# Second-layer normalisation chain divided between the vector and GpSimd engines, with alternating output buffers

A Trainium2 kernel in raw Bass, reviewed for correctness before it was run.

## The reference

~~~python
import numpy as np
import jax
import jax.numpy as jnp
def _softmax(x, axis=-1):
    return jax.nn.softmax(x, axis=axis)
def _gelu(x):
    return jax.nn.gelu(x, approximate=True)
def _silu(x):
    return jax.nn.silu(x)
def _sigmoid(x):
    return jax.nn.sigmoid(x)
def _layernorm(x, axis=-1, eps=1e-05):
    m = jnp.mean(x, axis=axis, keepdims=True)
    v = jnp.var(x, axis=axis, keepdims=True)
    return (x - m) / jnp.sqrt(v + eps)
def _scatter_add(tgt, idx, src, axis=0):
    return tgt.at[idx].add(src)
def _segment_sum(src, seg, n):
    return jax.ops.segment_sum(src, seg, n)
kernel_name = 'mk_adj_resnorm_d2_adj_r2_8fed75'
def setup_inputs(seed: int=0):
    np.random.seed(seed)
    _w = jnp.asarray
    def _rec_inputs():
        import jax
        import jax.numpy as jnp
        _gk = jax.random.key(seed)
        x = -0.0005207 + 1.001 * jax.random.normal(jax.random.fold_in(_gk, 1), (8192, 128), jnp.float32)
        _a = jax.random.bernoulli(jax.random.fold_in(_gk, 2), 0.000976562, (8192, 8192))
        _a = jnp.logical_or(_a, jnp.eye(8192, dtype=bool))
        _af = _a.astype(jnp.float32)
        _af = _af * jax.random.uniform(jax.random.fold_in(_gk, 3), (8192, 8192), jnp.float32, 0.05, 1)
        adj = _af
        return (x, adj)
    x, adj = _rec_inputs()
    def _L0_gnn_setup():
        import jax, jax.numpy as jnp
        import numpy as np
        IN_DIM = 128
        OUT_DIM = 128
        N = 8192
        key = jax.random.key(seed)
        k_x, k_adj, k_w, k_b = jax.random.split(key, 4)
        x = jax.random.normal(k_x, (N, IN_DIM), dtype=jnp.float32)
        adj = jax.random.uniform(k_adj, (N, N), dtype=jnp.float32)
        bound = 1.0 / np.sqrt(2 * IN_DIM)
        W = jax.random.uniform(k_w, (OUT_DIM, 2 * IN_DIM), dtype=jnp.float32, minval=-bound, maxval=bound)
        b = jax.random.uniform(k_b, (OUT_DIM,), dtype=jnp.float32, minval=-bound, maxval=bound)
        return {'x': x, 'adj': adj, 'W': W, 'b': b}
    _L0_gnn_all = _L0_gnn_setup()
    _L0_gnn_in = {k: v for k, v in _L0_gnn_all.items() if k in ('W', 'b')}
    del _L0_gnn_all
    def _L1_gnn_setup():
        import jax, jax.numpy as jnp
        import numpy as np
        ALPHA = 0.1
        N, F = (8192, 128)
        key = jax.random.key(seed)
        k1, k2, k3 = jax.random.split(key, 3)
        x = jax.random.normal(k1, (N, F), dtype=jnp.float32)
        adj = jax.random.uniform(k2, (N, N), dtype=jnp.float32)
        h = jax.random.normal(k3, (N, F), dtype=jnp.float32)
        return {'x': x, 'adj': adj, 'h': h}
    _L1_gnn_all = _L1_gnn_setup()
    _L1_gnn_in = {k: v for k, v in _L1_gnn_all.items() if k in ('h',)}
    del _L1_gnn_all
    return {'x': x, 'adj': adj, 'L0_gnn_W': _L0_gnn_in['W'], 'L0_gnn_b': _L0_gnn_in['b'], 'L1_gnn_h': _L1_gnn_in['h']}
def reference(x, adj, L0_gnn_W, L0_gnn_b, L1_gnn_h):
    import jax
    import jax.numpy as jnp
    def _L0_gnn_ref(x, adj, W, b):
        import jax, jax.numpy as jnp
        import numpy as np
        IN_DIM = 128
        OUT_DIM = 128
        N = 8192
        h_N = jnp.matmul(adj, x)
        h_cat = jnp.concatenate([x, h_N], axis=-1)
        out = jnp.maximum(jnp.einsum('nd,od->no', h_cat, W) + b, 0.0)
        return out
    def _L1_gnn_ref(x, adj, h):
        import jax, jax.numpy as jnp
        import numpy as np
        ALPHA = 0.1
        N, F = (8192, 128)
        return (1.0 - ALPHA) * (adj @ x) + ALPHA * h
    x = _layernorm(x + _L0_gnn_ref(x, adj, L0_gnn_W, L0_gnn_b), axis=-1)
    x = _layernorm(x + _L1_gnn_ref(x, adj, L1_gnn_h), axis=-1)
    return x
_drawn_inputs = setup_inputs
def setup_inputs(seed=0):
    import zlib
    import numpy as np
    out = dict(_drawn_inputs(seed))
    spreads = {}
    factors = {}
    for name, (base, spread) in spreads.items():
        noise = np.random.default_rng([zlib.crc32(name.encode()), seed]).standard_normal(out[name].shape)
        drawn = base * np.exp(spread * noise) if base else spread * noise
        out[name] = jnp.asarray(drawn.astype(out[name].dtype))
    for name, factor in factors.items():
        out[name] = (out[name] * factor).astype(out[name].dtype)
    return out
~~~

## The kernel before

This version passed the check below.

~~~python
from contextlib import ExitStack
import concourse.bass as bass
from concourse import mybir
F32 = mybir.dt.float32
F32R = mybir.dt.float32r
ALU = mybir.AluOpType
ACT = mybir.ActivationFunctionType
P = 128
NODES = 8192
FEAT = 128
GROUP = 512
GROUPS = NODES // GROUP
SUPERS = 8
PER_SUPER = GROUPS // SUPERS
LAG = GROUPS // 2
LAG_SUPER = SUPERS // 2
BLOCKS = GROUP // P
TILES = GROUPS
UNIT = 2 * GROUP
RAW_SLOTS = 4
SPLIT_SLOTS = 4
CHUNKS = 4
EPS = 1e-5
ALPHA = 0.1
CHAIN = 10
def second_pass_tiles(sup):
    return list(range((sup + LAG_SUPER if sup < LAG_SUPER else sup) * PER_SUPER, TILES))
class Body:
    def __init__(self, layer, sup, n, prev):
        self.layer, self.sup, self.n, self.prev = layer, sup, n, prev
        first = sup * PER_SUPER
        self.shared, self.extra = [], []
        if layer == 0:
            self.g = n
            own = list(range(first, TILES))
            self.shared = list(range(first))
            if sup < LAG_SUPER:
                self.base = n * (2 * TILES)
                self.stores = n
            else:
                self.extra = list(range(first - LAG, first))
                self.base = n * (2 * TILES + 2 * LAG) + (-LAG * 2 * LAG)
                self.stores = n * 2 + -LAG
        else:
            self.g = n - GROUPS
            own = second_pass_tiles(sup)
            before = PASS1_UNITS + sum(PER_SUPER * 2 * len(second_pass_tiles(s)) for s in range(sup))
            self.base = n * (2 * len(own)) + (before - (GROUPS + first) * 2 * len(own))
        self.tiles = ([("own", j) for j in own[:-2]] + [("shared", j) for j in self.shared[:-2]]
                      + [("extra", j) for j in self.extra] + [("shared", j) for j in self.shared[-2:]]
                      + [("own", j) for j in own[-2:]])
        self.units = 2 * len(self.tiles)
        self.after_extra = self.units - 8
        self.after_shared = self.units - 4
        self.late = layer == 1 and sup > 0
        if layer == 1:
            self.first2 = (self.base - PASS1_UNITS) // 2
    def slot(self, t):
        return t % RAW_SLOTS if self.layer == 0 else RING[(self.first2 + t) % len(RING)]
    def loaded(self, t):
        if self.layer == 0:
            return self.base * (16 // (2 * RAW_SLOTS)) + 16 * (t // RAW_SLOTS + 2)
        rounds = (self.first2 + t) // len(RING) + 1
        if self.slot(t) >= RAW_SLOTS:
            return 16 * rounds
        return 16 * (1 + PASS1_UNITS // (2 * RAW_SLOTS) + rounds)
PASS1_UNITS = GROUPS * 2 * TILES + (GROUPS - LAG) * 2 * LAG
UNITS = PASS1_UNITS + sum(PER_SUPER * 2 * len(second_pass_tiles(s)) for s in range(SUPERS))
RING = [4, 5, 6, 7, 8, 9, 0, 1, 10, 2, 3, 11]
def turns(eng, run, last_apart=False):
    for n in range(PER_SUPER):
        run(Body(0, 0, n, 0 if n else None))
    for sup in range(1, SUPERS - 1 if last_apart else SUPERS):
        with eng.Fori(sup * PER_SUPER, (sup + 1) * PER_SUPER) as n:
            run(Body(0, sup, n, 0))
    if last_apart:
        for n in range(GROUPS - PER_SUPER, GROUPS):
            run(Body(0, SUPERS - 1, n, 0))
    for n in range(GROUPS, 2 * GROUPS):
        run(Body(1, (n - GROUPS) // PER_SUPER, n, 1 if n > GROUPS else 0))
def positive(value):
    return not isinstance(value, int) or value > 0
def resnorm_kernel(nc, xp, xt, at, w, bias, ht, out, partial):
    ctx = ExitStack()
    with ctx:
        def sb(name, shape, dt=F32):
            return ctx.enter_context(nc.sbuf_tensor(name, shape, dt))
        def sem(name):
            return ctx.enter_context(nc.semaphore(name))
        y1 = sb("y1", [P, NODES], F32R)
        y2 = sb("y2", [P, NODES], F32R)
        y1f, y2f = (t[:, :].bitcast(F32) for t in (y1, y2))
        raw = sb("raw", [P, RAW_SLOTS, 2 * UNIT])
        a1 = sb("a1", [P, SPLIT_SLOTS, UNIT], F32R)
        a2 = sb("a2", [P, SPLIT_SLOTS, UNIT], F32R)
        a1f = a1[:, :, :].bitcast(F32)
        wt = sb("wt", [P, 2, FEAT])
        biasb = sb("biasb", [P, FEAT])
        side = sb("side", [P, GROUP])
        ident = side[:, :P]
        hT = sb("hT", [P, GROUP])
        sumT = sb("sumT", [P, GROUP])
        part = sb("part", [P, GROUP])
        xs = sb("xs", [P, GROUP])
        res = sb("res", [P, GROUP])
        nrm = sb("nrm", [P, GROUP])
        stats = sb("stats", [P, BLOCKS, 6])
        small = sb("small", [P, 13, BLOCKS])
        (msum, mdif, m2, mean, within, between, var, root, inv, half, root2, rstd, shift) = (
            small[:, k, :] for k in range(13))
        with nc.sbuf_tensor("xparts", [P, GROUPS, 2, GROUP], F32R) as xparts:
            pass
        spare = sb("spare", [P, GROUPS // 2, 2 * UNIT])
        xf = xparts[:, :, :, :].bitcast(F32)
        xflat = xf.rearrange("p g h c -> p (g h c)")
        acc = ctx.enter_context(nc.psum_tensor("acc", [P, 2 * GROUP], F32))
        acc2 = ctx.enter_context(nc.psum_tensor("acc2", [P, GROUP], F32))
        acc1 = ctx.enter_context(nc.psum_tensor("acc1", [P, GROUP], F32))
        z = ctx.enter_context(nc.psum_tensor("z", [P, GROUP], F32))
        const_loaded = sem("const_loaded")
        ident_zero = sem("ident_zero")
        ident_ready = sem("ident_ready")
        slot_loaded = [sem(f"slot_loaded{k}") for k in range(len(RING))]
        x1_ready = sem("x1_ready")
        x2_ready = sem("x2_ready")
        a1_ready = sem("a1_ready")
        a2_ready = sem("a2_ready")
        units_used = sem("units_used")
        xt_loaded = sem("xt_loaded")
        h_loaded = sem("h_loaded")
        xs_ready = sem("xs_ready")
        sum0_ready = sem("sum0_ready")
        sum1_ready = sem("sum1_ready")
        z_ready = sem("z_ready")
        chain = sem("chain")
        biased = sem("biased")
        root_ready = sem("root_ready")
        norm_ready = sem("norm_ready")
        y1_ready = sem("y1_ready")
        y2_ready = sem("y2_ready")
        part_ready = sem("part_ready")
        part_stored = sem("part_stored")
        part_loaded = sem("part_loaded")
        mid_loaded = sem("mid_loaded")
        mid_added = sem("mid_added")
        mid_ready = sem("mid_ready")
        out_stored = sem("out_stored")
        block = ctx.enter_context(nc.Block())
        def half_of(slot, half_):
            cols = slice(half_ * UNIT, (half_ + 1) * UNIT)
            return raw[:, slot, cols] if slot < RAW_SLOTS else spare[:, slot - RAW_SLOTS, cols]
        def chunk(tile, c, part_):
            return tile[:, c * (GROUPS // CHUNKS):(c + 1) * (GROUPS // CHUNKS), part_, :]
        def blocks(tile):
            return tile[:, :].rearrange("p (b f) -> p b f", b=BLOCKS)
        @block.sync
        def _(sp):
            for c in range(CHUNKS):
                sp.dma_start(raw[:, c, :], xp[c]).then_inc(slot_loaded[c], 16)
            ahead = [(g - GROUPS, j) for g in range(GROUPS, 2 * GROUPS)
                     for _, j in Body(1, (g - GROUPS) // PER_SUPER, g, 1).tiles]
            def second_pass_load(i):
                slot = RING[i % len(RING)]
                if i >= len(RING):
                    sp.wait_ge(a2_ready, PASS1_UNITS + 2 * (i - len(RING)) + 2)
                elif slot < RAW_SLOTS:
                    sp.wait_ge(a2_ready, PASS1_UNITS - 2 * (RAW_SLOTS - slot) + 2)
                else:
                    done = last_turn.tiles.index(("own" if slot == RING[-1] else "shared", 2 * (slot - RAW_SLOTS) + 1))
                    sp.wait_ge(units_used, last_turn.base + 2 * done + 2)
                    if slot == RING[-1]:
                        sp.wait_ge(xs_ready, GROUPS)
                tile = at[ahead[i][0], ahead[i][1]]
                place = raw[:, slot, :] if slot < RAW_SLOTS else spare[:, slot - RAW_SLOTS, :]
                sp.dma_start(place, tile).then_inc(slot_loaded[slot], 16)
            last_turn = Body(0, SUPERS - 1, GROUPS - 1, 0)
            early = RING.index(0)
            def turn(b):
                if b.layer == 1:
                    for t in range(len(b.tiles)):
                        if b.first2 + t >= early:
                            second_pass_load(b.first2 + t)
                    return
                for t, (kind, j) in enumerate(b.tiles):
                    tile = at[b.n + -LAG, j] if kind == "extra" else at[b.g, j]
                    sp.lower_val(tile.offset * 4)
                    if isinstance(b.n, int) and b.n == 0 and t < RAW_SLOTS:
                        sp.wait_ge(x2_ready, t + 1)
                    else:
                        sp.wait_ge(a2_ready, b.base + (2 * t - 2 * RAW_SLOTS + 2))
                    sp.dma_start(raw[:, b.slot(t), :], tile).then_inc(slot_loaded[b.slot(t)], 16)
                    if isinstance(b.n, int) and b.n == GROUPS - 1 and t >= 7 and t % 2 == 1 and (t - 7) // 2 < early:
                        second_pass_load((t - 7) // 2)
            turns(sp, turn, last_apart=True)
        @block.scalar
        def _(act):
            for c in range(CHUNKS):
                act.wait_ge(slot_loaded[c], 16)
                act.activation(chunk(xparts, c, 0), raw[:, c, :].rearrange("p (g c) -> p g c", g=GROUPS // CHUNKS),
                               ACT.Copy).then_inc(x1_ready, 1)
            def sum0_out(n):
                act.activation(sumT[:, :], acc[:, bass.ds(n % 2 * GROUP, GROUP)], ACT.Copy).then_inc(sum0_ready, 1)
            def root_step(n):
                act.wait_ge(chain, n * CHAIN + 5)
                act.activation(root, var, ACT.Sqrt).then_inc(root_ready, 1)
            def norm_step(n, layer):
                act.wait_ge(chain, n * CHAIN + CHAIN)
                if layer == 0:
                    if positive(n):
                        act.wait_ge(y2_ready, n)
                else:
                    act.wait_ge(y2_ready, GROUPS)
                    if positive(n - GROUPS):
                        act.wait_ge(out_stored, (n - GROUPS) * 16)
                for k in range(BLOCKS):
                    last = act.activation(blocks(nrm)[:, k, :], blocks(res)[:, k, :], ACT.Identity,
                                          bias=shift[:, k:k + 1], scale=rstd[:, k:k + 1])
                last.then_inc(norm_ready, 1)
            def y1_step(n):
                act.wait_ge(norm_ready, n + 1)
                act.activation(y1[:, bass.ds(n * GROUP, GROUP)], nrm[:, :], ACT.Copy).then_inc(y1_ready, 1)
            def turn(b):
                prev = b.n + -1
                for u in range(b.units):
                    if u % 2 == 0:
                        act.wait_ge(slot_loaded[b.slot(u // 2)], b.loaded(u // 2))
                    if not (isinstance(b.n, int) and b.n == 0 and u < SPLIT_SLOTS):
                        act.wait_ge(units_used, b.base + (u - SPLIT_SLOTS + 1))
                    act.activation(a1[:, u % SPLIT_SLOTS, :], half_of(b.slot(u // 2), u % 2),
                                   ACT.Copy).then_inc(a1_ready, 1)
                    if u == 2 and b.prev == 0:
                        act.wait_ge(units_used, b.base)
                        if positive(prev):
                            act.wait_ge(z_ready, prev)
                        sum0_out(prev)
                    if b.shared and not b.extra and u == b.after_shared + 2:
                        act.wait_ge(units_used, b.base + b.after_shared)
                        act.wait_ge(part_stored, b.stores * 16)
                        act.activation(part[:, :], acc1[:, :], ACT.Copy).then_inc(part_ready, 1)
                    if b.prev == 0:
                        if u == min(13, b.units - 1):
                            root_step(prev)
                        if u == min(19, b.units - 1):
                            norm_step(prev, 0)
                        if u == min(20, b.units - 1):
                            y1_step(prev)
                    if b.late:
                        if u == 0:
                            root_step(b.n + -2)
                        if u == 3:
                            norm_step(b.n + -2, 1)
            turns(act, turn)
            for n in (2 * GROUPS - 2, 2 * GROUPS - 1):
                root_step(n)
                norm_step(n, 1)
        @block.vector
        def _(dve):
            for c in range(CHUNKS):
                dve.wait_ge(x1_ready, c + 1)
                dve.tensor_tensor(chunk(xparts, c, 1), raw[:, c, :].rearrange("p (g c) -> p g c", g=GROUPS // CHUNKS),
                                  chunk(xf, c, 0), ALU.subtract).then_inc(x2_ready, 1)
            def sum1_out(n):
                dve.wait_ge(part_loaded, (n - GROUPS) * 16 + 16)
                dve.tensor_tensor(sumT[:, :], acc[:, bass.ds(n % 2 * GROUP, GROUP)], part[:, :],
                                  ALU.add).then_inc(sum1_ready, 1)
            def steps(n, layer, late=False):
                def done(ins):
                    ins.then_inc(chain, 1)
                def wait(k):
                    dve.wait_ge(chain, n * CHAIN + k)
                def bias_step():
                    if positive(n):
                        dve.wait_ge(norm_ready, n)
                    dve.wait_ge(const_loaded, 32)
                    dve.wait_ge(z_ready, n + 1)
                    dve.tensor_tensor(blocks(res), blocks(z), biasb[:, :].unsqueeze(1).broadcast_to([P, BLOCKS, FEAT]),
                                      ALU.add).then_inc(biased, 1)
                def step1():
                    dve.wait_ge(xs_ready, n + 1)
                    if layer == 0:
                        dve.wait_ge(biased, n + 1)
                        done(dve.scalar_tensor_tensor(res[:, :], res[:, :], 0.0, xs[:, :], ALU.max, ALU.add))
                    else:
                        dve.wait_ge(norm_ready, n)
                        dve.wait_ge(z_ready, n + 1)
                        done(dve.scalar_tensor_tensor(res[:, :], z[:, :], 1.0 - ALPHA, xs[:, :], ALU.mult, ALU.add))
                def step2():
                    wait(1)
                    for k in range(BLOCKS):
                        last = dve.bn_stats(stats[:, k, :], blocks(res)[:, k, :])
                    done(last)
                def step3():
                    wait(2)
                    dve.tensor_tensor(msum, stats[:, :, 1], stats[:, :, 4], ALU.add)
                    dve.tensor_tensor(mdif, stats[:, :, 1], stats[:, :, 4], ALU.subtract)
                    done(dve.tensor_tensor(m2, stats[:, :, 2], stats[:, :, 5], ALU.add))
                def step4():
                    wait(3)
                    dve.tensor_scalar(mean, msum, 0.5, None, ALU.mult)
                    dve.tensor_scalar(within, m2, 1.0 / FEAT, EPS, ALU.mult, ALU.add)
                    done(dve.scalar_tensor_tensor(between, mdif, 0.25, mdif, ALU.mult, ALU.mult))
                def step5():
                    wait(4)
                    done(dve.tensor_tensor(var, within, between, ALU.add))
                def step6():
                    dve.wait_ge(root_ready, n + 1)
                    done(dve.reciprocal(inv, root))
                def step7():
                    wait(6)
                    done(dve.scalar_tensor_tensor(half, inv, 0.5, var, ALU.mult, ALU.mult))
                def step8():
                    wait(7)
                    done(dve.scalar_tensor_tensor(root2, root, 0.5, half, ALU.mult, ALU.add))
                def step9():
                    wait(8)
                    done(dve.reciprocal(rstd, root2))
                def step10():
                    wait(9)
                    done(dve.scalar_tensor_tensor(shift, mean, -1.0, rstd, ALU.mult, ALU.mult))
                def split_step():
                    dve.wait_ge(y1_ready, n + 1)
                    at_n = bass.ds(n * GROUP, GROUP)
                    dve.tensor_tensor(y2[:, at_n], nrm[:, :], y1f[:, at_n], ALU.subtract).then_inc(y2_ready, 1)
                if layer == 0:
                    listed = [(7, bias_step), (8, step1), (9, step2), (10, step3), (11, step4), (12, step5),
                              (14, step6), (15, step7), (16, step8), (17, step9), (18, step10), (21, split_step)]
                elif late:
                    listed = [(1, step6), (1, step7), (1, step8), (2, step9), (2, step10)]
                else:
                    listed = [(3, step1), (4, step2), (5, step3), (6, step4), (7, step5)]
                return listed
            def turn(b):
                prev = b.n + -1
                todo = steps(prev, b.prev) if b.prev is not None else []
                if b.late:
                    todo = steps(b.n + -2, 1, late=True) + todo
                for u in range(b.units):
                    dve.wait_ge(a1_ready, b.base + (u + 1))
                    dve.tensor_tensor(a2[:, u % SPLIT_SLOTS, :],
                                      half_of(b.slot(u // 2), u % 2),
                                      a1f[:, u % SPLIT_SLOTS, :], ALU.subtract).then_inc(a2_ready, 1)
                    if u == 1 and b.prev == 1:
                        dve.wait_ge(units_used, b.base)
                        dve.wait_ge(z_ready, prev)
                        sum1_out(prev)
                    if b.extra and u == b.after_extra + 1:
                        dve.wait_ge(units_used, b.base + b.after_extra)
                        dve.wait_ge(mid_loaded, (b.n - LAG) * 16 + 16)
                        dve.tensor_tensor(part[:, :], acc2[:, :], part[:, :], ALU.add).then_inc(mid_added, 1)
                    if b.extra and u == b.after_extra + 2:
                        dve.wait_ge(mid_added, b.n - (LAG - 1))
                        dve.wait_ge(h_loaded, b.n * 32 + (16 - LAG * 32))
                        dve.scalar_tensor_tensor(part[:, :], hT[:, :], ALPHA / (1.0 - ALPHA), part[:, :],
                                                 ALU.mult, ALU.add).then_inc(mid_ready, 1)
                    if b.extra and u == b.after_shared + 2:
                        dve.wait_ge(units_used, b.base + b.after_shared)
                        dve.wait_ge(h_loaded, b.n * 32 + (32 - LAG * 32))
                        dve.wait_ge(part_stored, b.stores * 16 + 16)
                        dve.scalar_tensor_tensor(part[:, :], hT[:, :], ALPHA / (1.0 - ALPHA), acc1[:, :],
                                                 ALU.mult, ALU.add).then_inc(part_ready, 1)
                    for when, step in todo:
                        if min(when, b.units - 1) == u:
                            step()
            turns(dve, turn)
            dve.wait_ge(units_used, UNITS)
            dve.wait_ge(z_ready, 2 * GROUPS - 1)
            sum1_out(2 * GROUPS - 1)
            for n, late in ((2 * GROUPS - 2, True), (2 * GROUPS - 1, False), (2 * GROUPS - 1, True)):
                for _, step in steps(n, 1, late):
                    step()
        @block.tensor
        def _(pe):
            def x_parts(step):
                cols = slice(step % BLOCKS * FEAT, (step % BLOCKS + 1) * FEAT)
                return xparts[:, step // BLOCKS, 0, cols], xparts[:, step // BLOCKS, 1, cols]
            def y_parts(step):
                cols = slice(step * FEAT, (step + 1) * FEAT)
                return y1[:, cols], y2[:, cols]
            def three(dst, parts, slot, half_, first, last):
                w1, w2 = parts
                cols = slice(half_ * GROUP, (half_ + 1) * GROUP)
                pe.matmul(dst, w1, a1[:, slot, cols], start=first, stop=False)
                pe.matmul(dst, w2, a1[:, slot, cols], start=False, stop=False)
                return pe.matmul(dst, w1, a2[:, slot, cols], start=False, stop=last)
            def epilogue(n, layer):
                if layer == 0:
                    pe.wait_ge(const_loaded, 32)
                    pe.wait_ge(xt_loaded, n * 16 + 16)
                    pe.wait_ge(sum0_ready, n + 1)
                    for k in range(BLOCKS):
                        rows = slice(k * P, (k + 1) * P)
                        pe.matmul(z[:, rows], side[:, rows], wt[:, 0, :], start=True, stop=False)
                        last = pe.matmul(z[:, rows], sumT[:, rows], wt[:, 1, :], start=False, stop=True)
                else:
                    pe.wait_ge(ident_ready, 1)
                    pe.wait_ge(sum1_ready, n - (GROUPS - 1))
                    for k in range(BLOCKS):
                        rows = slice(k * P, (k + 1) * P)
                        last = pe.transpose(z[:, rows], sumT[:, rows], ident)
                last.then_inc(z_ready, 1)
            def turn(b):
                own = acc[:, bass.ds(b.n % 2 * GROUP, GROUP)]
                for t, (kind, j) in enumerate(b.tiles):
                    if isinstance(b.n, int) and b.n == 0 and j % (TILES // CHUNKS) == 0:
                        pe.wait_ge(x2_ready, j // (TILES // CHUNKS) + 1)
                    if kind == "shared" and j == b.shared[0]:
                        pe.wait_ge(y2_ready, b.shared[-1])
                        pe.wait_ge(part_ready, b.n - 1)
                    if kind == "shared" and j == b.shared[-1]:
                        pe.wait_ge(y2_ready, len(b.shared))
                    if b.layer == 1 and isinstance(b.n, int):
                        if t == 0:
                            pe.wait_ge(y2_ready, GROUPS - 1)
                        if j == GROUPS - 1:
                            pe.wait_ge(y2_ready, GROUPS)
                    for half_ in range(2):
                        u = 2 * t + half_
                        slot = u % SPLIT_SLOTS
                        pe.wait_ge(a2_ready, b.base + (u + 1))
                        for s in range(2):
                            step = j * BLOCKS + 2 * half_ + s
                            sub = (half_, s)
                            if kind == "extra":
                                last = three(acc2[:, :], y_parts(step), slot, s,
                                             (j, sub) == (b.extra[0], (0, 0)), (j, sub) == (b.extra[-1], (1, 1)))
                                continue
                            last = three(own, x_parts(step) if b.layer == 0 else y_parts(step), slot, s,
                                         (t, sub) == (0, (0, 0)), (t, sub) == (len(b.tiles) - 1, (1, 1)))
                            if kind == "shared":
                                last = three(acc1[:, :], y_parts(step), slot, s,
                                             (j, sub) == (b.shared[0], (0, 0)), (j, sub) == (b.shared[-1], (1, 1)))
                        last.then_inc(units_used, 1)
                    if b.prev == 1 - t:
                        epilogue(b.n + -1, b.prev)
            turns(pe, turn)
            pe.wait_ge(chain, (2 * GROUPS - 2) * CHAIN + 1)
            epilogue(2 * GROUPS - 1, 1)
        @block.gpsimd
        def _(pool):
            pool.dma_start(wt[:, :, :], w).then_inc(const_loaded, 16)
            pool.dma_start(biasb[:, :], bias).then_inc(const_loaded, 16)
            pool.memset(part[:, :], 0.0).then_inc(part_ready, 1)
            pool.wait_ge(part_ready, 1)
            for g in range(PER_SUPER):
                pool.dma_start(partial[g], part[:, :]).then_inc(part_stored, 16)
            pool.wait_ge(x2_ready, CHUNKS)
            def turn(b):
                first = isinstance(b.n, int) and b.n == 0
                at_g = bass.ds(b.g * GROUP, GROUP)
                if b.layer == 0:
                    if not first:
                        pool.wait_ge(z_ready, b.n)
                    pool.dma_start(side[:, :], xt[:, at_g]).then_inc(xt_loaded, 16)
                    if b.extra:
                        pool.dma_start(hT[:, :], ht[:, bass.ds(b.n * GROUP + -LAG * GROUP, GROUP)]).then_inc(h_loaded, 16)
                        pool.wait_ge(part_stored, b.stores * 16)
                        pool.dma_start(part[:, :], partial[b.n + -LAG]).then_inc(mid_loaded, 16)
                        pool.wait_ge(mid_ready, b.n - (LAG - 1))
                    if not first:
                        pool.wait_ge(chain, b.n * CHAIN + (1 - CHAIN))
                    pool.tensor_tensor(xs[:, :], xflat[:, bass.ds(b.g * (2 * GROUP), GROUP)],
                                       xflat[:, bass.ds(b.g * (2 * GROUP) + GROUP, GROUP)], ALU.add).then_inc(xs_ready, 1)
                    if b.extra:
                        pool.dma_start(partial[b.n + -LAG], part[:, :]).then_inc(part_stored, 16)
                        pool.dma_start(hT[:, :], ht[:, at_g]).then_inc(h_loaded, 16)
                    if b.shared:
                        pool.wait_ge(part_ready, b.n)
                        pool.dma_start(partial[b.g], part[:, :]).then_inc(part_stored, 16)
                else:
                    if isinstance(b.n, int) and b.n == GROUPS:
                        pool.wait_ge(z_ready, GROUPS)
                        pool.memset(ident, 0.0).then_inc(ident_zero, 1)
                        pool.wait_ge(ident_zero, 1)
                        pool.affine_select(out=ident, in_=ident, compare_op=ALU.not_equal, fill=1.0,
                                           base=0, pattern=[[-1, P]], channel_multiplier=1).then_inc(ident_ready, 1)
                        pool.wait_ge(part_stored, (GROUPS + GROUPS - LAG) * 16)
                    else:
                        pool.wait_ge(sum1_ready, b.n - GROUPS)
                    pool.dma_start(part[:, :], partial[b.g]).then_inc(part_loaded, 16)
                    if b.late:
                        store(b.n + -2)
                    pool.wait_ge(chain, b.n * CHAIN + (1 - CHAIN))
                    if isinstance(b.n, int) and b.n == GROUPS:
                        pool.wait_ge(y2_ready, GROUPS)
                    pool.tensor_tensor(xs[:, :], y1f[:, at_g], y2f[:, at_g], ALU.add).then_inc(xs_ready, 1)
            def store(n):
                pool.wait_ge(norm_ready, n + 1)
                pool.dma_start(out[n - GROUPS], blocks(nrm)).then_inc(out_stored, 16)
            turns(pool, turn)
            store(2 * GROUPS - 2)
            store(2 * GROUPS - 1)
            pool.wait_ge(out_stored, GROUPS * 16)
def kernel(x, adj, L0_gnn_W, L0_gnn_b, L1_gnn_h):
    import numpy as np
    import concourse.bacc as bacc
    from concourse.bass_utils import run_bass_kernel_spmd
    x, adj, w, b, h = (np.asarray(a) for a in (x, adj, L0_gnn_W, L0_gnn_b, L1_gnn_h))
    c = np.ascontiguousarray
    arrays = {
        "xp": c(x.reshape(CHUNKS, -1, P, FEAT).transpose(0, 2, 1, 3)).reshape(CHUNKS, P, -1),
        "xt": c(x.T),
        "ht": c(h.T),
        "at": c(adj.reshape(GROUPS, GROUP, TILES, BLOCKS, P).transpose(0, 2, 4, 3, 1)).reshape(
            GROUPS, TILES, P, BLOCKS * GROUP),
        "w": c(w.reshape(FEAT, 2, FEAT).transpose(2, 1, 0)),
        "bias": c(np.broadcast_to(b, (P, FEAT))),
    }
    nc = bacc.Bacc("TRN2", target_bir_lowering=False, num_devices=1)
    ins = {k: nc.dram_tensor(k, a.shape, mybir.dt.from_np(a.dtype), kind="ExternalInput").ap()
           for k, a in arrays.items()}
    out = nc.dram_tensor("out", (NODES, FEAT), F32, kind="ExternalOutput").ap()
    partial = nc.dram_tensor("partial", (GROUPS, P, GROUP), F32).ap()
    resnorm_kernel(nc, ins["xp"], ins["xt"], ins["at"], ins["w"], ins["bias"], ins["ht"],
                   out.rearrange("(g b p) f -> g p b f", g=GROUPS, b=BLOCKS), partial)
    r = run_bass_kernel_spmd(nc, [arrays], core_ids=[0])
    return r.results[0]["out"]
~~~

## The change

The change takes load off the vector engine in the second layer. The small per-row statistics run on GpSimd as plain `tensor_tensor` and `tensor_scalar` steps, and the vector engine keeps only the residual add, `bn_stats` and the reciprocal. The square-root refinement becomes a Newton step on the reciprocal root, and `CHAIN` grows from 10 to 12. Layer-two rows are normalised in place, alternating between `res` and `nrm`.

~~~diff
--- before.py
+++ after.py
@@ -21,9 +21,9 @@
 SPLIT_SLOTS = 4
 CHUNKS = 4
 EPS = 1e-5
 ALPHA = 0.1
-CHAIN = 10
+CHAIN = 12
 def second_pass_tiles(sup):
     return list(range((sup + LAG_SUPER if sup < LAG_SUPER else sup) * PER_SUPER, TILES))
 class Body:
     def __init__(self, layer, sup, n, prev):
@@ -104,11 +104,11 @@
         xs = sb("xs", [P, GROUP])
         res = sb("res", [P, GROUP])
         nrm = sb("nrm", [P, GROUP])
         stats = sb("stats", [P, BLOCKS, 6])
-        small = sb("small", [P, 13, BLOCKS])
-        (msum, mdif, m2, mean, within, between, var, root, inv, half, root2, rstd, shift) = (
-            small[:, k, :] for k in range(13))
+        small = sb("small", [P, 15, BLOCKS])
+        (msum, mdif, m2, nmean, within, half, between, var, root, inv, square, term, factor, rstd, shift) = (
+            small[:, k, :] for k in range(15))
         with nc.sbuf_tensor("xparts", [P, GROUPS, 2, GROUP], F32R) as xparts:
             pass
         spare = sb("spare", [P, GROUPS // 2, 2 * UNIT])
         xf = xparts[:, :, :, :].bitcast(F32)
@@ -148,8 +148,45 @@
         block = ctx.enter_context(nc.Block())
         def half_of(slot, half_):
             cols = slice(half_ * UNIT, (half_ + 1) * UNIT)
             return raw[:, slot, cols] if slot < RAW_SLOTS else spare[:, slot - RAW_SLOTS, cols]
+        def norm_buffer(n):
+            return (res, nrm)[n % 2]
+        def moment_steps(eng, n):
+            def step3():
+                eng.wait_ge(chain, n * CHAIN + 2)
+                eng.tensor_tensor(msum, stats[:, :, 1], stats[:, :, 4], ALU.add)
+                eng.tensor_tensor(mdif, stats[:, :, 1], stats[:, :, 4], ALU.subtract)
+                eng.tensor_tensor(m2, stats[:, :, 2], stats[:, :, 5], ALU.add).then_inc(chain, 1)
+            def step4():
+                eng.wait_ge(chain, n * CHAIN + 3)
+                eng.tensor_scalar(nmean, msum, -0.5, None, ALU.mult)
+                eng.tensor_scalar(within, m2, 1.0 / FEAT, EPS, ALU.mult, ALU.add)
+                eng.tensor_scalar(half, mdif, 0.5, None, ALU.mult).then_inc(chain, 1)
+            def step5():
+                eng.wait_ge(chain, n * CHAIN + 4)
+                eng.tensor_tensor(between, half, half, ALU.mult).then_inc(chain, 1)
+            def step6():
+                eng.wait_ge(chain, n * CHAIN + 5)
+                eng.tensor_tensor(var, within, between, ALU.add).then_inc(chain, 1)
+            return [step3, step4, step5, step6]
+        def root_steps(eng, n):
+            def step8():
+                eng.wait_ge(chain, n * CHAIN + 7)
+                eng.tensor_tensor(square, inv, inv, ALU.mult).then_inc(chain, 1)
+            def step9():
+                eng.wait_ge(chain, n * CHAIN + 8)
+                eng.tensor_tensor(term, square, var, ALU.mult).then_inc(chain, 1)
+            def step10():
+                eng.wait_ge(chain, n * CHAIN + 9)
+                eng.tensor_scalar(factor, term, -0.5, 1.5, ALU.mult, ALU.add).then_inc(chain, 1)
+            def step11():
+                eng.wait_ge(chain, n * CHAIN + 10)
+                eng.tensor_tensor(rstd, factor, inv, ALU.mult).then_inc(chain, 1)
+            def step12():
+                eng.wait_ge(chain, n * CHAIN + 11)
+                eng.tensor_tensor(shift, nmean, rstd, ALU.mult).then_inc(chain, 1)
+            return [step8, step9, step10, step11, step12]
         def chunk(tile, c, part_):
             return tile[:, c * (GROUPS // CHUNKS):(c + 1) * (GROUPS // CHUNKS), part_, :]
         def blocks(tile):
             return tile[:, :].rearrange("p (b f) -> p b f", b=BLOCKS)
@@ -200,21 +237,20 @@
                                ACT.Copy).then_inc(x1_ready, 1)
             def sum0_out(n):
                 act.activation(sumT[:, :], acc[:, bass.ds(n % 2 * GROUP, GROUP)], ACT.Copy).then_inc(sum0_ready, 1)
             def root_step(n):
-                act.wait_ge(chain, n * CHAIN + 5)
+                act.wait_ge(chain, n * CHAIN + 6)
                 act.activation(root, var, ACT.Sqrt).then_inc(root_ready, 1)
             def norm_step(n, layer):
                 act.wait_ge(chain, n * CHAIN + CHAIN)
                 if layer == 0:
                     if positive(n):
                         act.wait_ge(y2_ready, n)
+                    before, after = res, nrm
                 else:
-                    act.wait_ge(y2_ready, GROUPS)
-                    if positive(n - GROUPS):
-                        act.wait_ge(out_stored, (n - GROUPS) * 16)
+                    before = after = norm_buffer(n)
                 for k in range(BLOCKS):
-                    last = act.activation(blocks(nrm)[:, k, :], blocks(res)[:, k, :], ACT.Identity,
+                    last = act.activation(blocks(after)[:, k, :], blocks(before)[:, k, :], ACT.Identity,
                                           bias=shift[:, k:k + 1], scale=rstd[:, k:k + 1])
                 last.then_inc(norm_ready, 1)
             def y1_step(n):
                 act.wait_ge(norm_ready, n + 1)
@@ -265,10 +301,8 @@
                                   ALU.add).then_inc(sum1_ready, 1)
             def steps(n, layer, late=False):
                 def done(ins):
                     ins.then_inc(chain, 1)
-                def wait(k):
-                    dve.wait_ge(chain, n * CHAIN + k)
                 def bias_step():
                     if positive(n):
                         dve.wait_ge(norm_ready, n)
                     dve.wait_ge(const_loaded, 32)
@@ -280,56 +314,32 @@
                     if layer == 0:
                         dve.wait_ge(biased, n + 1)
                         done(dve.scalar_tensor_tensor(res[:, :], res[:, :], 0.0, xs[:, :], ALU.max, ALU.add))
                     else:
-                        dve.wait_ge(norm_ready, n)
+                        dve.wait_ge(chain, n * CHAIN)
+                        if n - GROUPS < 2:
+                            dve.wait_ge(y2_ready, GROUPS)
+                        else:
+                            dve.wait_ge(out_stored, (n - GROUPS - 1) * 16)
                         dve.wait_ge(z_ready, n + 1)
-                        done(dve.scalar_tensor_tensor(res[:, :], z[:, :], 1.0 - ALPHA, xs[:, :], ALU.mult, ALU.add))
+                        done(dve.scalar_tensor_tensor(norm_buffer(n)[:, :], z[:, :], 1.0 - ALPHA, xs[:, :], ALU.mult, ALU.add))
                 def step2():
-                    wait(1)
+                    dve.wait_ge(chain, n * CHAIN + 1)
+                    source = res if layer == 0 else norm_buffer(n)
                     for k in range(BLOCKS):
-                        last = dve.bn_stats(stats[:, k, :], blocks(res)[:, k, :])
+                        last = dve.bn_stats(stats[:, k, :], blocks(source)[:, k, :])
                     done(last)
-                def step3():
-                    wait(2)
-                    dve.tensor_tensor(msum, stats[:, :, 1], stats[:, :, 4], ALU.add)
-                    dve.tensor_tensor(mdif, stats[:, :, 1], stats[:, :, 4], ALU.subtract)
-                    done(dve.tensor_tensor(m2, stats[:, :, 2], stats[:, :, 5], ALU.add))
-                def step4():
-                    wait(3)
-                    dve.tensor_scalar(mean, msum, 0.5, None, ALU.mult)
-                    dve.tensor_scalar(within, m2, 1.0 / FEAT, EPS, ALU.mult, ALU.add)
-                    done(dve.scalar_tensor_tensor(between, mdif, 0.25, mdif, ALU.mult, ALU.mult))
-                def step5():
-                    wait(4)
-                    done(dve.tensor_tensor(var, within, between, ALU.add))
-                def step6():
-                    dve.wait_ge(root_ready, n + 1)
-                    done(dve.reciprocal(inv, root))
-                def step7():
-                    wait(6)
-                    done(dve.scalar_tensor_tensor(half, inv, 0.5, var, ALU.mult, ALU.mult))
-                def step8():
-                    wait(7)
-                    done(dve.scalar_tensor_tensor(root2, root, 0.5, half, ALU.mult, ALU.add))
-                def step9():
-                    wait(8)
-                    done(dve.reciprocal(rstd, root2))
-                def step10():
-                    wait(9)
-                    done(dve.scalar_tensor_tensor(shift, mean, -1.0, rstd, ALU.mult, ALU.mult))
                 def split_step():
                     dve.wait_ge(y1_ready, n + 1)
                     at_n = bass.ds(n * GROUP, GROUP)
                     dve.tensor_tensor(y2[:, at_n], nrm[:, :], y1f[:, at_n], ALU.subtract).then_inc(y2_ready, 1)
+                def step7():
+                    dve.wait_ge(root_ready, n + 1)
+                    done(dve.reciprocal(inv, root))
                 if layer == 0:
-                    listed = [(7, bias_step), (8, step1), (9, step2), (10, step3), (11, step4), (12, step5),
-                              (14, step6), (15, step7), (16, step8), (17, step9), (18, step10), (21, split_step)]
-                elif late:
-                    listed = [(1, step6), (1, step7), (1, step8), (2, step9), (2, step10)]
-                else:
-                    listed = [(3, step1), (4, step2), (5, step3), (6, step4), (7, step5)]
-                return listed
+                    return ([(7, bias_step), (8, step1), (9, step2)] + list(zip((10, 11, 12, 12), moment_steps(dve, n)))
+                            + [(14, step7)] + list(zip((15, 15, 16, 17, 18), root_steps(dve, n))) + [(21, split_step)])
+                return [(1, step7)] if late else [(3, step1), (4, step2)]
             def turn(b):
                 prev = b.n + -1
                 todo = steps(prev, b.prev) if b.prev is not None else []
                 if b.late:
@@ -338,8 +348,11 @@
                     dve.wait_ge(a1_ready, b.base + (u + 1))
                     dve.tensor_tensor(a2[:, u % SPLIT_SLOTS, :],
                                       half_of(b.slot(u // 2), u % 2),
                                       a1f[:, u % SPLIT_SLOTS, :], ALU.subtract).then_inc(a2_ready, 1)
+                    for when, step in todo:
+                        if min(when, b.units - 1) == u:
+                            step()
                     if u == 1 and b.prev == 1:
                         dve.wait_ge(units_used, b.base)
                         dve.wait_ge(z_ready, prev)
                         sum1_out(prev)
@@ -357,11 +370,8 @@
                         dve.wait_ge(h_loaded, b.n * 32 + (32 - LAG * 32))
                         dve.wait_ge(part_stored, b.stores * 16 + 16)
                         dve.scalar_tensor_tensor(part[:, :], hT[:, :], ALPHA / (1.0 - ALPHA), acc1[:, :],
                                                  ALU.mult, ALU.add).then_inc(part_ready, 1)
-                    for when, step in todo:
-                        if min(when, b.units - 1) == u:
-                            step()
             turns(dve, turn)
             dve.wait_ge(units_used, UNITS)
             dve.wait_ge(z_ready, 2 * GROUPS - 1)
             sum1_out(2 * GROUPS - 1)
@@ -466,8 +476,11 @@
                     if b.shared:
                         pool.wait_ge(part_ready, b.n)
                         pool.dma_start(partial[b.g], part[:, :]).then_inc(part_stored, 16)
                 else:
+                    if b.late:
+                        for step in root_steps(pool, b.n - 2):
+                            step()
                     if isinstance(b.n, int) and b.n == GROUPS:
                         pool.wait_ge(z_ready, GROUPS)
                         pool.memset(ident, 0.0).then_inc(ident_zero, 1)
                         pool.wait_ge(ident_zero, 1)
@@ -476,19 +489,26 @@
                         pool.wait_ge(part_stored, (GROUPS + GROUPS - LAG) * 16)
                     else:
                         pool.wait_ge(sum1_ready, b.n - GROUPS)
                     pool.dma_start(part[:, :], partial[b.g]).then_inc(part_loaded, 16)
-                    if b.late:
-                        store(b.n + -2)
+                    if b.prev == 1:
+                        for step in moment_steps(pool, b.n - 1):
+                            step()
                     pool.wait_ge(chain, b.n * CHAIN + (1 - CHAIN))
                     if isinstance(b.n, int) and b.n == GROUPS:
                         pool.wait_ge(y2_ready, GROUPS)
                     pool.tensor_tensor(xs[:, :], y1f[:, at_g], y2f[:, at_g], ALU.add).then_inc(xs_ready, 1)
+                    if b.late:
+                        store(b.n - 2)
             def store(n):
                 pool.wait_ge(norm_ready, n + 1)
-                pool.dma_start(out[n - GROUPS], blocks(nrm)).then_inc(out_stored, 16)
+                pool.dma_start(out[n - GROUPS], blocks(norm_buffer(n))).then_inc(out_stored, 16)
             turns(pool, turn)
+            for step in root_steps(pool, 2 * GROUPS - 2):
+                step()
             store(2 * GROUPS - 2)
+            for step in moment_steps(pool, 2 * GROUPS - 1) + root_steps(pool, 2 * GROUPS - 1):
+                step()
             store(2 * GROUPS - 1)
             pool.wait_ge(out_stored, GROUPS * 16)
 def kernel(x, adj, L0_gnn_W, L0_gnn_b, L1_gnn_h):
     import numpy as np
~~~

## The check

The check is the build for the chip, then a run in the instruction-level simulator with its race detector on. The run must end, and the outputs must be finite and agree with the reference within bounds. The ways it can end:

A. it passes
B. a data race: two accesses to the same memory (SBUF, PSUM or DRAM) that nothing orders, a PSUM bank conflict among them
C. a semaphore race: a wait that different increments can meet, or an increment or clear that is not ordered with a wait and can change what the wait sees
D. deadlock or hang: instructions wait on each other for ever, whether the build finds the cycle, the simulator stops, or the run times out
E. NaN or inf turns up in an output or on the way
F. wrong values: finite, but they differ from the reference by more than the check allows
G. a read of memory that was never written or still holds another tile's data, or an access out of bounds
H. the build refuses the kernel: no space, an operand or instruction that the hardware rules do not allow, or a check of the builder such as low-precision accumulation
I. the chip stops the program with an error

## The review, before the run

**Chain counts.** Each group makes 12 increments: step1, step2, four moment steps, step7 and five root steps. That matches `CHAIN = 12`. In layer two they alternate between engines but stay totally ordered. Step1 waits `chain, n * CHAIN`, the GpSimd steps wait on +2..+5 and +7..+11, and step7 waits on `root_ready`, which follows +6. Safe.

**Scratch columns.** There are fifteen names for fifteen columns. `stats`, `var`, `root` and the temporaries are reused only after the previous group's twelfth increment. `rstd` and `shift` are read by ACT in norm(n). Their next write follows step7(n+1), which needs root_step(n+1), and ACT issues that after norm(n). Safe.

**Deadlock.** In turn n:
- ACT's root(n-2) at u=0 needs moments from GpSimd turn n-1.
- DVE step7 at u=1 needs that root.
- GpSimd root steps need step7.
- ACT's norm at u=3 and DVE's step1 need the root steps.

The shortest turns have 4 units, so step1 and step2 fall at u=3 in list order. The moved `todo` loop puts step7 before `sum1_out`, and nothing in step7 needs that sum. At n=16 there are 16 units; steps 8 to 12 and the split clamp to u=15 in order. No cycle found.

**Buffer hand-over.** step1(16) and step1(17) wait `y2_ready, GROUPS`, so layer one has finished with `res` and `nrm`. `xs`, `z`, `sumT` and `part` keep their ordering.

**Numerics.** `inv * (1.5 - 0.5 * inv² * var)` is the Newton step for the reciprocal root. `nmean` carries the minus sign and `between = (mdif/2)²` is unchanged in value.

**Space and operands.** `small` grows by 32 bytes per partition. The tensors sum to about 212,816 bytes against about 208 KiB, which is tight but fits. GpSimd touches only SBUF.

**`out_stored`, least trusted.** Previously `norm_step` waited `out_stored, (n - GROUPS) * 16`. Store n therefore could not be issued until every earlier store had landed. That wait is gone, and step1 now carries `dve.wait_ge(out_stored, (n - GROUPS - 1) * 16)`.

Inside the turns this still orders the stores. `store(b.n - 2)` comes after the GpSimd wait for step1(n-1), and step1(n-1) has already waited for all stores through n-3. At most one store is in flight at each such wait.

The tail breaks that pattern. After turn 31, GpSimd runs `root_steps(pool, 2 * GROUPS - 2)`, then `store(2 * GROUPS - 2)`, and only then `moment_steps(pool, 2 * GROUPS - 1)`. With numbers:
- store(29) is issued at the end of turn 31. Only the 13 stores 16..28 are known complete, from step1(30)'s wait for 208.
- store(30) needs root steps 30 and `norm_ready` 31. ACT's norm(30) waits only for chain 372. Nothing there waits for store(29) or for step1(31).
- step1(31) waits `out_stored` ≥ 224, meaning store(29), before overwriting `nrm`, which store(29) reads.

Both stores add 16 to one semaphore and can be in flight together, so 224 can be reached by a mixture of their increments. The Trainium skill's DMA page says a semaphore shared by two in-flight DMAs can satisfy the first one's wait early, and that neither queue nor engine orders their completion. If increments from store(30) fill the count, step1(31) overwrites `nrm` under store(29).

Every other DMA semaphore here has per-slot counters, a causal hand-over between transfers, or a wait for the full total, so this is the only ambiguous wait. The natural report is a semaphore race. A detector that sees only the memory conflict would report a data race on `nrm`. One that treats the GpSimd queue as first-in first-out would pass it.

Chances: A 29%, B 9%, C 52%, D 3%, E 1%, F 1%, G 1%, H 3%, I 1%.
Forecast: C

## The result

The version failed with a semaphore race.

~~~text
SemaphoreRace: Pool (I-12466) increments semaphore 138:out_stored from 224 to 240 and is not ordered after DVE (I-6409)'s wait for it >= 224, which can be met by Pool (I-12454) (incremented it to 224) and also by this update: on hardware the wait may pass after either.
~~~

## The repair

A later version passed the same check. Against the failing version:

~~~diff
--- before.py
+++ after.py
@@ -144,7 +144,7 @@
         mid_loaded = sem("mid_loaded")
         mid_added = sem("mid_added")
         mid_ready = sem("mid_ready")
-        out_stored = sem("out_stored")
+        out_stored = [sem("even_out_stored"), sem("odd_out_stored")]
         block = ctx.enter_context(nc.Block())
         def half_of(slot, half_):
             cols = slice(half_ * UNIT, (half_ + 1) * UNIT)
@@ -319,7 +319,7 @@
                         if n - GROUPS < 2:
                             dve.wait_ge(y2_ready, GROUPS)
                         else:
-                            dve.wait_ge(out_stored, (n - GROUPS - 1) * 16)
+                            dve.wait_ge(out_stored[n % 2], (n - GROUPS) // 2 * 16)
                         dve.wait_ge(z_ready, n + 1)
                         done(dve.scalar_tensor_tensor(norm_buffer(n)[:, :], z[:, :], 1.0 - ALPHA, xs[:, :], ALU.mult, ALU.add))
                 def step2():
@@ -501,7 +501,7 @@
                         store(b.n - 2)
             def store(n):
                 pool.wait_ge(norm_ready, n + 1)
-                pool.dma_start(out[n - GROUPS], blocks(norm_buffer(n))).then_inc(out_stored, 16)
+                pool.dma_start(out[n - GROUPS], blocks(norm_buffer(n))).then_inc(out_stored[n % 2], 16)
             turns(pool, turn)
             for step in root_steps(pool, 2 * GROUPS - 2):
                 step()
@@ -509,7 +509,8 @@
             for step in moment_steps(pool, 2 * GROUPS - 1) + root_steps(pool, 2 * GROUPS - 1):
                 step()
             store(2 * GROUPS - 1)
-            pool.wait_ge(out_stored, GROUPS * 16)
+            for stored in out_stored:
+                pool.wait_ge(stored, GROUPS // 2 * 16)
 def kernel(x, adj, L0_gnn_W, L0_gnn_b, L1_gnn_h):
     import numpy as np
     import concourse.bacc as bacc
~~~

## Why

**The fault.** Every output store adds 16 to one semaphore: `pool.dma_start(out[n - GROUPS], blocks(norm_buffer(n))).then_inc(out_stored, 16)`. In layer two the residual add, step1, waits on that count from group 18 on with `dve.wait_ge(out_stored, (n - GROUPS - 1) * 16)`. It does so to protect the buffer it is about to overwrite.

**Which trip.** With `GROUPS = 16`, the wait equals 224 only when n - 17 = 14, so n = 31. That is step1(31), in the vector engine's tail. It means to wait for the fourteenth store, store(29). Stores 16 to 29 add 14 × 16 = 224, so I-12454 is store(29) and I-12466, which goes from 224 to 240, is store(30).

**Why the turns are safe.** In turn n, GpSimd runs `pool.wait_ge(chain, b.n * CHAIN + (1 - CHAIN))` before `store(b.n - 2)`. That count is reached when step1(n-1) finishes. From n-1 = 18 on, step1(n-1) has passed its own wait for stores up to n-3. The next increment, store(n-2), therefore always comes after that wait.

**Why the tail is not.** GpSimd runs `root_steps(pool, 2 * GROUPS - 2)`, then `store(2 * GROUPS - 2)`, and only then `moment_steps(pool, 2 * GROUPS - 1)`. Store(30) depends on the root steps of group 30 and on `norm_ready` reaching 31. ACT's norm(30) waits only for `chain` at 31 × 12 = 372. Step1(31) also waits for `chain` 372. Both wait for that same count, step1(31) for `xs_ready`, `z_ready` and `out_stored` besides, and neither waits for the other.

GpSimd does not wait for store(29) to finish before it issues store(30). The two stores can thus be in flight together, and the wait for 224 can be met by a mixture of their increments. The message puts it at the level of whole updates: "the wait may pass after either".

**What the change removed.** Before, `norm_step` waited `act.wait_ge(out_stored, (n - GROUPS) * 16)`, and `store(n)` waits for that norm. No store could be issued until all earlier ones had landed, so the single count was unambiguous.

**The repair.** `out_stored` becomes two semaphores chosen by `n % 2`, the same parity that `norm_buffer` uses. Step1 now waits `out_stored[n % 2]` for `(n - GROUPS) // 2 * 16`.
- For n = 31 that is 7 × 16 = 112 on the odd semaphore, the stores of 17, 19, …, 29. Store(30) adds to the even one and cannot help meet it. The next odd increment is store(31). It follows `moment_steps(pool, 2 * GROUPS - 1)`, whose first step waits for `chain` 374, after step1(31).
- For n = 30 it is 112 on the even semaphore, stores 16 to 28. Store(30) comes after step1(30) through turn 31's `chain` wait.

In general store(n+2) depends on step1(n+2), which has waited for store(n). At most one store per semaphore is in flight. This cures the ordering and does not merely silence the check: each wait now proves that the buffer it guards has been stored. The final loop waits for 8 × 16 on each semaphore and only follows from the split. No other line of the change is touched by the repair.

A wait by GpSimd for `chain` (2 * GROUPS - 1) * CHAIN + 1 before `store(2 * GROUPS - 2)` would also order the pair (not run).

The evidence does not settle whether another finding would have followed this one in the failing version. The repaired version, with everything else kept, passes.

## On a chip

It could do harm on a chip: the Trainium skill's DMA page says each of the 16 engines adds its own increment, and that two DMAs in flight on one semaphore can satisfy the first one's wait early. By the code, step1(31) could then overwrite `nrm` while store(29) still reads it, and part of one output group could be wrong. Nothing shown measures how often the timing would allow it.

## The review in hindsight

The review was right and named the very pair in the message. The deciding step was to treat the tail apart from the turns. In the turns it showed that store(n-2) follows step1(n-1)'s wait. It then wrote that "The tail breaks that pattern" and listed what store(30) really waits for: "Nothing there waits for store(29) or for step1(31)." With the count worked out as 224 for store(29), the wait and the stray increment both followed.

It also noticed that the removed `act.wait_ge(out_stored, (n - GROUPS) * 16)` had been keeping the stores one at a time, which explains why the earlier version passed. It separated the semaphore finding from the memory conflict on `nrm` that would follow from it, and gave C the larger share. The space, scratch-column and chain-count checks it closed are consistent with the repaired version passing with those lines unchanged.

## What to carry to other kernels

When a wait on a DMA's semaphore is moved or removed, check whether it was also what kept two DMAs on that semaphore from being in flight together. For each wait on a DMA's semaphore that is not for the full total, name the next increment and find the line that puts it after the wait, or after all earlier increments have landed. Do this again for code after the loop, where the loop's hand-over between engines may be missing. When buffers alternate, give each buffer its own completion semaphore, and check that a buffer's next store is issued after the wait for its previous one.
